# A change to a kernel

A Trainium2 kernel in raw Bass. Each change is traced through the code before it is run; then its result is given, and at the end why.

## The inputs

From the reference program:

~~~python
kernel_name = 'mk_seq_postln_d2_jaxref_r8_18b9cc'
~~~

The reference program's inputs, by name, type and shape:

~~~text
L0_attn_x: float32 [4, 1024, 128]
L0_attn_Mq: float32 [128, 512]
L0_attn_Mk: float32 [128, 512]
L0_attn_Mv: float32 [128, 128]
L0_ffn_q_w: float32 [128, 128]
L0_ffn_q_b: float32 [128]
L0_ffn_k_w: float32 [128, 64]
L0_ffn_k_b: float32 [64]
L0_ffn_v_w: float32 [128, 64]
L0_ffn_v_b: float32 [64]
L0_ffn_o_w: float32 [128, 128]
L0_ffn_o_b: float32 [128]
L0_ffn_router_w: float32 [128, 8]
L0_ffn_router_b: float32 [8]
L0_ffn_w1: float32 [8, 128, 256]
L0_ffn_b1: float32 [8, 256]
L0_ffn_w2: float32 [8, 256, 128]
L0_ffn_b2: float32 [8, 128]
L1_attn_W1: float32 [128, 128]
L1_attn_conv_w: float32 [128, 1, 3]
L1_attn_conv_b: float32 [128]
L1_attn_A: float32 [256]
L1_attn_Wb: float32 [256, 128]
L1_attn_bb: float32 [256]
L1_attn_Wc: float32 [128, 256]
L1_attn_bc: float32 [128]
L1_attn_Wd: float32 [128, 128]
L1_attn_bd: float32 [128]
L1_attn_Wdelta: float32 [256, 128]
L1_attn_bdelta: float32 [256]
L1_attn_W2: float32 [128, 128]
L1_attn_Wlast: float32 [128, 128]
L1_ffn_gate_w: float32 [8, 128]
L1_ffn_gate_b: float32 [8]
L1_ffn_w1: float32 [8, 512, 128]
L1_ffn_b1: float32 [8, 512]
L1_ffn_w2: float32 [8, 128, 512]
L1_ffn_b2: float32 [8, 128]
~~~

## The kernel

This version passes the check below. Parts that the changes do not touch are left out, as marked.

~~~python
import math
from contextlib import ExitStack
import concourse.bass as bass
import numpy as np
from concourse import mybir
F32 = mybir.dt.float32
F32R = mybir.dt.float32r
ACT = mybir.ActivationFunctionType
ALU = mybir.AluOpType
AX = mybir.AxisListType.X
ds = bass.ds
D = 128
B, S = 4, 1024
N = B * S
# ... lines 15 to 39 left out
    def sem(self, name):
        self.sems.append(self.nc.alloc_semaphore(name=name))
        return self.sems[-1]
# ... lines 43 to 271 left out
                nc.vector.memset(xT[:, 0:PAD], 0.0).then_inc(pads_zero, 1)
                dve.wait_ge(keys_in, 16)
                nc.vector.tensor_scalar(w_k[:, :, :], w_k[:, :, :], 0.125, None, ALU.mult).then_inc(keys_scaled, 1)
                nc.vector.memset(probs[:, G - 2:G, :], 0.0).then_inc(zeroed, 1)
                nc.vector.memset(scaled[:, :, :, :], 0.0).then_inc(zeroed, 1)
                nc.vector.memset(xT[:, PAD + N:PAD + N + TAIL], 0.0).then_inc(pads_zero, 1)
                nc.vector.memset(y[:, S + N:], 0.0).then_inc(pads_zero, 1)
                dve.wait_ge(constants_in, 16 * len(opening["constants"]))
                nc.vector.tensor_copy(k_init[:, :], less_one.broadcast_to([D, S])).then_inc(k_init_set, 1)
                to, ident, mean_w = centre
                nc.vector.tensor_tensor(to, ident, mean_w, ALU.subtract).then_inc(centre_made, 1)
                key_max(0, 0)
                with dve.Fori(0, TILES - HEADS_OF + 1, HEADS_OF) as first:
                    for h in range(HEADS_OF):
                        head = first + h
                        for g in range(G):
                            n = head * G + g
                            key_max(h * G + g + 1, n + 1)
                            if g == 2:
                                dve.wait_ge(mixed_done, CREDIT + head * G)
                                before = ds(PAD + (head - 1) * TILE, TILE)
                                nc.vector.tensor_tensor(y[:, ds(S + (head - 1) * TILE, TILE)], xT[:, before], mixed,
                                                        ALU.add).then_inc(y_done, 1)
                            dve.wait_ge(exp_done, CREDIT + n + 1)
                            nc.vector.reciprocal(inv[:, g:g + 1], total[:, g:g + 1]).then_inc(inv_done, 1)
                dve.wait_ge(mixed_done, CREDIT + TILES * G)
                nc.vector.tensor_tensor(y[:, S + N - TILE:S + N], xT[:, N:N + TILE], mixed,
                                        ALU.add).then_inc(y_done, 1)
            @block.gpsimd
            def _(pool):
                nc.gpsimd.memset(blank[:, :, :], 0.0).then_inc(blank_zero, 1)
                pool.wait_ge(zeroed, 2)
                pool.wait_ge(values_copied, CHUNKS)
                pool.sem_inc(scaled_done, CREDIT)
                with pool.Fori(0, B) as b:
                    with pool.Fori(0, G) as h:
                        head = b * G + h
                        for g in range(G):
                            n = head * G + g
                            pool.wait_ge(inv_done, n + 1)
                            pool.wait_ge(mixed_done, CREDIT + n - G + 1)
                            pool.sem_inc(pool_turn, 1)
                            nc.gpsimd.tensor_tensor(
                                scaled[:, g, :, :].rearrange("p j (e c) -> p j e c", c=48)[:, :, :, 0:16],
                                values[:, ds(b * G, G), 16 * g:16 * g + 16].rearrange("p (j e) d -> p j e d", e=2),
                                inv[:, g:g + 1].unsqueeze(2).unsqueeze(3).broadcast_to([TILE, G // 2, 2, 16]),
                                ALU.mult).then_inc(scaled_done, 1)
HG = 4
KPH = 4
GROUPS = 4
MAX_ROWS = 16
UNITS = S // TILE
BLOCKS_OF = 2 * GROUPS
BLOCKS_ALL = B * BLOCKS_OF
PAIRS = 16
LEAD = 6
HEADS = (2, 3, 0, 1)
PARTS_OF = 4
SPREADS = 16 * PARTS_OF * HG
class SecondTiles:
    def __init__(self, core, st, even, w_out):
        self.k, self.q, self.w_out = [even[0]], [even[1]], w_out
        self.k_init = core.sb("m_k_init", [D, S], F32R, st)
        self.v_aug = core.sb("m_v_aug", [D, GROUPS, UNITS, HG, 32], F32, st)
        self.w_group = core.sb("w_group", [D, D + 1], F32, st)
        self.w_v = core.sb("w_v4", [D, 64], F32, st)
        self.small = core.sb("small", [D, 2], F32, st)
    def add(self, core, st):
        self.k.append(core.sb("m_k1", [D, GROUPS, S], F32R, st))
        self.q.append(core.sb("m_q1", [D, GROUPS, S], F32R, st))
        self.plain = core.sb("m_plain", [D, 2, BANK], F32, st)
        self.high = core.sb("m_high", [D, S], F32R, st)
        self.low = core.sb("m_low", [D, S], F32R, st)
        self.values = core.sb("values4", [TILE, TILES, 64], F32, st)
# ... lines 346 to 358 stand in the diff
def entry_stage(core, src, dst, mean_w, tiles, bias_out):
    nc = core.nc
    CH = N // BANK
    PROJECT_AT = 4
    with ExitStack() as st:
        squared = core.sb("ln0_squared", [D, 2, BANK], F32, st)
        log_var = core.sb("ln0_log_var", [D, 2, BANK], F32, st)
        inverse = core.sb("ln0_inverse", [D, 2, BANK], F32, st)
        eps = core.sb("ln0_eps", [D, 1], F32, st)
        mean = core.ps("ln0_mean", [D, 2, BANK], st)
        var = core.ps("ln0_var", [D, 2, BANK], st)
        joint = core.ps("ln0_joint", [D, 2, BANK], st)
        acc = core.ps("ln0_values", [D, 2, BANK], st)
        eps_set = core.sem("ln0_eps_set")
        mean_done = core.sem("ln0_mean_done")
        centred = core.sem("ln0_centred")
        squared_done = core.sem("ln0_squared_done")
        var_done = core.sem("ln0_var_done")
        log_done = core.sem("ln0_log_done")
        inverse_done = core.sem("ln0_inverse_done")
        normed = core.sem("ln0_normed")
        joint_done = core.sem("ln0_joint_done")
        plain_done = core.sem("ln0_plain_done")
        high_done = core.sem("ln0_high_done")
        bias_ready = core.sem("ln0_bias_ready")
        bias_done = core.sem("ln0_bias_done")
        values_done = core.sem("ln0_values_done")
        values_taken = core.sem("ln0_values_taken")
        def tokens(c):
            return slice(c * BANK, (c + 1) * BANK)
# ... lines 389 to 396 stand in the diff
                    if c >= 2:
                        pe.wait_ge(centred, c - 1)
                    nc.tensor.matmul(mean[:, c % 2, :], mean_w, src[:, tokens(c)], start=True, stop=True).then_inc(mean_done, 1)
                def variance(c):
                    pe.wait_ge(squared_done, c + 1)
                    if c >= 2:
                        pe.wait_ge(log_done, c - 1)
                    nc.tensor.matmul(var[:, c % 2, :], mean_w, squared[:, c % 2, :],
                                     start=True, stop=True).then_inc(var_done, 1)
                def project(half):
                    pe.wait_ge(normed, half + 1)
                    nc.tensor.matmul(joint[:, half, :], tiles.w_group[:, 0:D], dst[:, tokens(half)],
                                     start=True, stop=True).then_inc(joint_done, 1)
                def value(batch):
                    pe.wait_ge(normed, 2 * batch + 2)
                    if batch == 1:
                        pe.wait_ge(bias_done, 1)
                    if batch >= 2:
                        pe.wait_ge(values_taken, batch - 1)
                    for t in range(UNITS):
                        at = batch * S + t * TILE
                        last = nc.tensor.matmul(acc[:, batch % 2, t * 64:(t + 1) * 64], dst[:, at:at + TILE], tiles.w_v[:, :],
                                                start=True, stop=True)
                    last.then_inc(values_done, 1)
                average(0)
                average(1)
                nc.tensor.matmul(acc[:, 1, 0:1], tiles.w_out[:, :], tiles.small[:, 1:2], start=True,
# ... lines 424 to 435 stand in the diff
                        value(1)
                value(2)
                value(3)
            @block.scalar
            def _(act):
                def square(c):
                    act.wait_ge(centred, c + 1)
                    if c >= 2:
                        act.wait_ge(var_done, c - 1)
                    nc.scalar.activation(squared[:, c % 2, :], dst[:, tokens(c)], ACT.Square).then_inc(squared_done, 1)
                def invert(c):
                    act.wait_ge(var_done, c + 1)
                    if c >= 2:
                        act.wait_ge(inverse_done, c - 1)
                    nc.scalar.activation(log_var[:, c % 2, :], var[:, c % 2, :], ACT.Ln, bias=eps[:, :]).then_inc(log_done, 1)
                    act.wait_ge(log_done, c + 1)
                    if c >= 2:
                        act.wait_ge(normed, c - 1)
                    nc.scalar.activation(inverse[:, c % 2, :], log_var[:, c % 2, :], ACT.Exp,
                                         scale=-0.5).then_inc(inverse_done, 1)
                def plain_copy(half):
                    act.wait_ge(joint_done, half + 1)
                    nc.scalar.activation(tiles.plain[:, half, :], joint[:, half, :], ACT.Identity,
                                         bias=tiles.w_group[:, D:D + 1]).then_inc(plain_done, 1)
                def take_values(batch):
                    act.wait_ge(values_done, batch + 1)
                    nc.scalar.activation(tiles.values[:, batch * UNITS:(batch + 1) * UNITS, :].rearrange("p t d -> p (t d)"),
                                         acc[:, batch % 2, :], ACT.Copy).then_inc(values_taken, 1)
                act.preload_act_table_set("natural_log_exp_and_others")
                act.wait_ge(eps_set, 1)
                square(0)
                square(1)
                for c in range(CH):
                    invert(c)
                    if c + 2 < CH:
                        square(c + 2)
                    if c == 2:
                        plain_copy(0)
                    if c == 3:
                        plain_copy(1)
                    if c == 6:
                        take_values(0)
                for batch in range(1, B):
                    take_values(batch)
            @block.vector
            def _(dve):
                def centre(c):
                    dve.wait_ge(mean_done, c + 1)
                    nc.vector.tensor_tensor(dst[:, tokens(c)], src[:, tokens(c)], mean[:, c % 2, :],
                                            ALU.subtract).then_inc(centred, 1)
                def scale(c):
                    dve.wait_ge(inverse_done, c + 1)
                    dve.wait_ge(squared_done, c + 1)
                    dve.wait_ge(centred, c + 1)
                    nc.vector.tensor_tensor(dst[:, tokens(c)], dst[:, tokens(c)], inverse[:, c % 2, :],
                                            ALU.mult).then_inc(normed, 1)
                nc.vector.memset(eps[:, :], EPS).then_inc(eps_set, 1)
                centre(0)
                centre(1)
                dve.wait_ge(bias_ready, 1)
                nc.vector.tensor_tensor(bias_out, tiles.small[:, 0:1], acc[:, 1, 0:1], ALU.add).then_inc(bias_done, 1)
                for c in range(CH):
                    if c + 2 < CH:
                        centre(c + 2)
                    scale(c)
            @block.gpsimd
            def _(pool):
                for half in range(2):
                    of = slice(half * BANK, (half + 1) * BANK)
                    pool.wait_ge(plain_done, half + 1)
                    nc.gpsimd.tensor_copy(tiles.high[:, of], tiles.plain[:, half, :]).then_inc(high_done, 1)
                    pool.wait_ge(high_done, half + 1)
# ... lines 508 to 514 stand in the diff
    first = n % GROUPS == 0
    last = first and number > 0
    for u in range(UNITS):
        half = 0
        for kind in "EMEEMEW" if first and u == 2 else "EMEwEMEw":
            if kind == "E":
                items.append(("E", HEADS[at % HG], u))
                at += 1
                if last and (u, at % HG) in ((4, 2), (4, 0)):
                    items.append(("XL"[at % HG // 2], None, None))
            elif kind == "M":
                items.append(("M", pair, None))
                pair += 1
            elif number == 0 and u < 2:
                continue
            elif kind == "W":
                items.append(("W", u - 2, None))
            else:
                items.append(("W", u - 2, half))
                half = 1 - half
        if last and u == 1:
            items.append(("S", None, None))
        if n in (1, 2) and u == 0 and number < BLOCKS_ALL - BLOCKS_OF:
            items.append(("P", n - 1, None))
        if n % GROUPS == 3 and number > GROUPS and u == 2:
            items.append(("R", None, None))
        if number + 1 == BLOCKS_ALL and u in (0, 3, 5, 6):
            items.append(("A  Y GZ"[u], None, None))
        if u == 6 and number + 1 < BLOCKS_ALL:
            items.append(("C", None, None))
        if last and u == 7:
            items.append(("O", None, None))
    return items
class BestTwo:
    WIDE, NARROW = 5, 6
    def __init__(self, core, room, tiles, name):
        self.nc, self.tiles, self.step, self.done = core.nc, tiles, core.sem(f"{name}_step"), 0
        self.p, self.left, self.cand, self.first, self.second = (
            room[:, n * tiles * E:(n + 1) * tiles * E].rearrange("p (t e) -> p t e", e=E) for n in range(self.WIDE))
        at = self.WIDE * tiles * E
        self.m0, self.total, self.inv, self.m1, self.m2, self.r = (
            room[:, at + n * tiles:at + (n + 1) * tiles] for n in range(self.NARROW))
    @staticmethod
    def columns(tiles):
        return tiles * (BestTwo.WIDE * E + BestTwo.NARROW)
    def then(self, instruction):
        self.done += 1
        instruction.then_inc(self.step, 1)
        self.dve.wait_ge(self.step, self.done)
    def wide(self, a):
        return a.unsqueeze(2).broadcast_to([TILE, self.tiles, E])
    def row(self, a):
        return a.unsqueeze(1).broadcast_to([TILE, self.tiles, E])
    def reduce(self, out, a, op):
        self.then(self.nc.vector.tensor_reduce(out, a, AX, op))
    def tt(self, out, a, b, op):
        self.then(self.nc.vector.tensor_tensor(out, a, b, op))
    def shift(self, dve, x, bias):
        self.dve = dve
        self.tt(x, x, self.row(bias), ALU.add)
        self.reduce(self.m0, x, ALU.max)
        self.tt(x, x, self.wide(self.m0), ALU.subtract)
    def normalize(self):
        self.reduce(self.total, self.p, ALU.add)
        self.then(self.nc.vector.reciprocal(self.inv, self.total))
        self.tt(self.p, self.p, self.wide(self.inv), ALU.mult)
    def pick(self, out, a, m, order):
        self.reduce(m, a, ALU.max)
        self.tt(self.cand, a, self.wide(m), ALU.is_equal)
        self.tt(self.cand, self.cand, self.row(order), ALU.mult)
        self.reduce(self.r, self.cand, ALU.max)
        self.tt(out, self.cand, self.wide(self.r), ALU.is_equal)
    def pick_first(self, order):
        self.pick(self.first, self.p, self.m1, order)
    def pick_second(self, order):
# ... lines 590 to 602 left out
def second_attention_stage(core, xT, tiles, ident, bias_out, mla, router, logits, weights, iota, gate, gate_dram,
# ... lines 604 to 606 left out
    BROUGHT = 16 * HG
    k, q, v_aug, plain, high, low = tiles.k, tiles.q, tiles.v_aug, tiles.plain, tiles.high, tiles.low
    w_group, w_out, values, split_done, spread = tiles.w_group, tiles.w_out, tiles.values, tiles.split_done, tiles.spread
    with ExitStack() as st:
# ... lines 611 to 615 left out
        row_max = core.sb("m_row_max", [D, 4, HG], F32, st)
        max_cols = core.sb("m_max_cols", [D, 4, HG, 32], F32R, st)
        identr = core.sb("m_ident", [D, D], F32R, st)
        probs = core.sb("m_probs", [D, SLOTS, HG, BANK], F32, st)
        log_sum = core.sb("m_log_sum", [D, BANK], F32, st)
        ready = core.sem("m_ready")
        odd_set = core.sem("m_odd_set")
        v_staged = core.sem("m_v_staged")
        ring_full = core.sem("m_ring_full")
        ring_taken = core.sem("m_ring_taken")
        pair_full = core.sem("m_pair_full")
        pair_taken = core.sem("m_pair_taken")
        q_ready = core.sem("m_q_ready")
        high_done = core.sem("m_high_done")
        row_max_done = core.sem("m_row_max_done")
        parts_hi = core.sem("m_parts_hi")
        cols_done = core.sem("m_cols_done")
        weighed = core.sem("m_weighed")
        sums_done = core.sem("m_sums_done")
        divisors_in = core.sem("m_divisors_in")
        log_done = core.sem("m_log_done")
        inverse_done = core.sem("m_inverse_done")
        ao_done = core.sem("m_ao_done")
        turn = core.sem("m_turn")
        piece_in = core.sem("m_piece_in")
        piece_hi = core.sem("m_piece_hi")
        piece_done = core.sem("m_piece_done")
        to_exp = core.sem("m_to_exp")
        room = values[:, :, :].rearrange("p t f -> p (t f)")
        best_first = BestTwo(core, room, FIRST, "m_best_first")
        best = BestTwo(core, room[:, BestTwo.columns(FIRST):], EARLY - FIRST, "m_best")
        ahead = plain[0:E, :, :].rearrange("p a n -> p (a n)")
        exped = core.sem("m_exped")
        gates_done = core.sem("m_gates_done")
        gates_turned = core.sem("m_gates_turned")
        rows_set = core.sem("m_rows_set")
        rows_written = core.sem("m_rows_written")
        x_high_done = core.sem("m_x_high_done")
        x_low_done = core.sem("m_x_low_done")
        loaded = core.sem("m_loaded")
        PIECES = 4
        SPLIT_FROM = BLOCKS_ALL - BLOCKS_OF + 1
        PIECE = 2 * BANK
        def piece(tile, n):
            return tile[:, :, :].rearrange("p g s -> p (g s)")[:, n * PIECE:(n + 1) * PIECE]
        ORDER = [second_attention_order(number) for number in range(BLOCKS_ALL)]
        IN_RING = "EPCOR"
        KINDS = ["C"]
        START = []
        UNIT_AT = {}
        for number, items in enumerate(ORDER):
            START.append(len(KINDS))
            for kind, which, u in items:
                if kind in IN_RING:
                    if kind == "E":
                        UNIT_AT[number, u] = len(KINDS)
                    elif kind in "POR":
                        UNIT_AT[number, kind] = len(KINDS)
                    KINDS.append(kind)
        BY_VECTOR = [sum(kind == "C" for kind in KINDS[:at + 1]) for at in range(len(KINDS))]
        def by_scalar(at):
            return at + 1 - BY_VECTOR[at]
        with nc.Block() as block:
            @block.tensor
            def _(pe):
                def bank(at):
                    if at >= 3:
                        if KINDS[at - 3] == "C":
                            pe.wait_ge(q_ready, BY_VECTOR[at - 3])
                        else:
                            pe.wait_ge(ring_taken, by_scalar(at - 3))
                    return ring[:, at % 3, :]
                def largest(pair):
                    number = pair // PAIRS
                    batch, n = divmod(number, BLOCKS_OF)
                    h, g = divmod(n, GROUPS)
                    if pair % PAIRS == 0 and h == 0:
                        pe.wait_ge(spread[g], SPREADS * (2 * batch + 1))
                        pe.wait_ge(tiles.first_q[g], SPREADS)
                    if pair >= 2:
                        pe.wait_ge(pair_taken, pair - 1)
                    t, a, jp = pair % PAIRS // 4, pair // 2 % 2, pair % 2
                    at = h * BANK + t * TILE
                    for m in range(2):
                        rows = slice(64 * jp + 32 * m, 64 * jp + 32 * m + 32)
                        last = nc.tensor.matmul(pairs[:, pair % 2, m, :], q[batch % 2][rows, g, at:at + TILE],
                                                k[batch % 2][rows, g, a * BANK:(a + 1) * BANK], start=True, stop=True)
                    last.then_inc(pair_full, 1)
                def columns(number, o):
                    pe.wait_ge(cols_done, number + 1)
                    for t in range(4):
                        last = nc.tensor.matmul(o[:, t * TILE:(t + 1) * TILE],
                                                max_cols[:, t, :, :].rearrange("p j c -> p (j c)"),
                                                identr[:, :], start=True, stop=True)
                    last.then_inc(ring_full, 1)
                def score(number, head, u, o):
                    batch, n = divmod(number, BLOCKS_OF)
                    if u == 0 and head == HEADS[0]:
                        pe.wait_ge(q_ready, number + 1)
                    rows = slice(32 * head, 32 * head + 32)
                    nc.tensor.matmul(o, k[batch % 2][rows, n % GROUPS, u * TILE:(u + 1) * TILE], q_max[rows, number % 2, :],
                                     start=True, stop=True).then_inc(ring_full, 1)
                def weigh(number, u, half):
                    if u < 0:
                        number, u = number - 1, u + UNITS
                    g = number % GROUPS
                    of = slice(0, BANK) if half is None else slice(half * BANK // 2, (half + 1) * BANK // 2)
                    pe.wait_ge(ring_taken, by_scalar(UNIT_AT[number, u]))
                    if g == 0 and u == 0 and number:
                        pe.wait_ge(sums_done, number // GROUPS)
                    if number % BLOCKS_OF < GROUPS and u == 0:
                        pe.wait_ge(v_staged, GROUPS * (number // BLOCKS_OF) + g + 1)
                    for j in range(HG):
                        last = nc.tensor.matmul(acc[32 * j:32 * j + 32, of], v_aug[:, g, u, j, :], probs[:, u % SLOTS, j, of],
                                                start=(g == 0 and u == 0),
                                                stop=(g == GROUPS - 1 and u == UNITS - 1 and half == 1))
                    if half != 0:
                        last.then_inc(weighed, 1)
                def project(batch, half, o):
                    at = batch * S + PAD + half * BANK
                    nc.tensor.matmul(o, w_group[:, 0:D], xT[:, at:at + BANK],
                                     start=True, stop=True).then_inc(ring_full, 1)
                def put_out(f, o):
                    pe.wait_ge(ao_done, f + 1)
                    nc.tensor.matmul(o, w_out[:, :], ao[:, :], start=True, stop=True).then_inc(ring_full, 1)
                def route(f, o):
                    pe.wait_ge(ring_taken, by_scalar(UNIT_AT[GROUPS * (f + 1), "O"]))
                    for t in range(4):
                        at = S + f * BANK + t * TILE
                        last = nc.tensor.matmul(o[:, t * E:(t + 1) * E], mla[:, at:at + TILE], router[:, 0:E],
                                                start=True, stop=True)
                    last.then_inc(ring_full, 1)
                def turn_gates():
                    pe.wait_ge(pair_taken, PAIRS * BLOCKS_ALL)
                    pe.wait_ge(gates_done, 1)
                    for c in range(ROWS_AHEAD):
                        for t in range(4):
                            last = nc.tensor.matmul(pairs[0:E, c, 0, t * TILE:(t + 1) * TILE], gate[:, 4 * c + t, :],
                                                    ident, start=True, stop=True)
                        last.then_inc(gates_turned, 1)
                for pair in range(PAIRS + LEAD):
                    largest(pair)
                    if pair == PAIRS + 3:
                        pe.wait_ge(ready, 1)
                        columns(0, ring[:, 0, :])
                for number in range(BLOCKS_ALL):
                    at = START[number]
                    for kind, which, u in ORDER[number]:
                        if kind == "M":
                            pair = PAIRS * (number + 1) + LEAD + which
                            if pair < PAIRS * BLOCKS_ALL:
                                largest(pair)
                        elif kind == "W":
                            weigh(number, which, u)
                        elif kind == "G":
                            turn_gates()
# ... lines 772 to 859 left out
            def _(dve):
# ... lines 861 to 865 left out
                def row_maxima(number):
                    halves = half_max[:, number % 2, :].rearrange("p (t a j) -> p t a j", a=2, j=HG)
# ... lines 868 to 876 left out
                nc.vector.tensor_copy(identr[:, :], ident).then_inc(turn, 1)
                nc.vector.memset(max_cols[:, :, :, :].bitcast(F32), 0.0).then_inc(turn, 1)
                nc.vector.memset(divisors[:, :], 1.0).then_inc(turn, 1)
                dve.wait_ge(turn, 3)
                dve.sem_inc(ready, 1)
                for pair in range(PAIRS + LEAD):
                    largest(pair)
                    if pair == PAIRS:
                        row_maxima(0)
                    if pair == PAIRS + 3:
                        add_columns(0, 0, 1)
                for number in range(BLOCKS_ALL):
                    at = START[number]
                    for kind, which, u in ORDER[number]:
                        if kind == "M":
                            pair = PAIRS * (number + 1) + LEAD + which
                            if pair < PAIRS * BLOCKS_ALL:
                                largest(pair)
                            if which == PAIRS - LEAD and number + 1 < BLOCKS_ALL:
                                row_maxima(number + 1)
                        elif kind == "C":
                            add_columns(number + 1, at % 3, at + 1)
                        at += kind in IN_RING
                dve.wait_ge(ring_taken, by_scalar(UNIT_AT[3 * GROUPS - 1, "R"]))
                dve.wait_ge(v_staged, GROUPS * B)
                best_first.shift(dve, logits[:, 0:FIRST, :], router[:, E:2 * E])
                dve.sem_inc(to_exp, 1)
                dve.wait_ge(exped, 1)
                best_first.normalize()
                best_first.pick_first(iota[:, E:2 * E])
                best_first.pick_second(iota[:, E:2 * E])
                best_first.gates(gate[:, 0:FIRST, :])
                dve.sem_inc(gates_done, 1)
                dve.wait_ge(ring_taken, by_scalar(UNIT_AT[BLOCKS_ALL - 1, "R"]))
                best.shift(dve, logits[:, FIRST:EARLY, :], router[:, E:2 * E])
                dve.sem_inc(to_exp, 1)
                dve.wait_ge(exped, 2)
                best.normalize()
                best.pick_first(iota[:, E:2 * E])
                best.pick_second(iota[:, E:2 * E])
                best.gates(gate[:, FIRST:EARLY, :])
            @block.sync
            def _(sp):
                for g in range(1, GROUPS):
                    spread_group(sp, tiles, 0, g, (0,), spread[g])
                for g in range(GROUPS):
                    sp.dma_start(k[1][:, g, :].bitcast(F32), tiles.k_init[:, :].bitcast(F32)).then_inc(odd_set, 16)
                    sp.dma_start(q[1][:, g, :].bitcast(F32), xT[:, PAD + N:PAD + N + S]).then_inc(odd_set, 16)
                sp.wait_ge(odd_set, 16 * 2 * GROUPS)
                for batch in range(1, B):
                    sp.wait_ge(split_done, 2 * batch + 2)
                    for g in range(GROUPS):
                        spread_group(sp, tiles, batch, g, (0, 1), spread[g])
                for g in range(GROUPS):
                    sp.wait_ge(spread[g], SPREADS * (2 * B - 1))
                for n in range(PIECES):
                    if n:
                        sp.wait_ge(piece_done, n)
                    sp.dma_start(plain[:, :, :].rearrange("p a n -> p (a n)"), weights[n]).then_inc(piece_in, 16)
                sp.wait_ge(piece_in, 16 * PIECES)
                for to, at in loads:
                    sp.dma_start(to, at).then_inc(loaded, 16)
                for c in range(ROWS_AHEAD):
                    sp.wait_ge(rows_set, c + 1)
                    sp.dma_start(gate_dram[:, c * BANK:(c + 1) * BANK],
                                 ahead[:, c * BANK:(c + 1) * BANK]).then_inc(rows_written, 16)
                sp.wait_ge(rows_written, 16 * ROWS_AHEAD)
                sp.wait_ge(loaded, 16 * len(loads))
            @block.gpsimd
            def _(pool):
                def stage_values(g, batch):
                    nc.gpsimd.tensor_copy(v_aug[:, g, :, :, KPH * g:KPH * g + KPH],
                                          values[:, batch * UNITS:(batch + 1) * UNITS, 4 * HG * g:4 * HG * (g + 1)]
                                          .rearrange("p t (j f) -> p t j f", f=KPH)).then_inc(v_staged, 1)
                def split(batch, half, number):
                    of = slice(half * BANK, (half + 1) * BANK)
                    pool.wait_ge(ring_taken, by_scalar(UNIT_AT[number, "P"]))
                    for g in range(GROUPS):
                        pool.wait_ge(spread[g], (2 * batch - 1) * SPREADS)
                        pool.wait_ge(tiles.first_q[g], SPREADS)
                    nc.gpsimd.tensor_copy(high[:, of], plain[:, half, :]).then_inc(high_done, 1)
                    pool.wait_ge(high_done, 2 * batch - 2 + half + 1)
                    nc.gpsimd.tensor_tensor(low[:, of], plain[:, half, :], high[:, of].bitcast(F32),
                                            ALU.subtract).then_inc(split_done, 1)
                def largest(number):
                    pool.wait_ge(row_max_done, number + 1)
                    nc.gpsimd.tensor_copy(max_cols[:, :, :, MAX_ROWS], row_max[:, :, :]).then_inc(parts_hi, 1)
                    pool.wait_ge(parts_hi, number + 1)
                    nc.gpsimd.tensor_tensor(max_cols[:, :, :, MAX_ROWS + 1], row_max[:, :, :],
                                            max_cols[:, :, :, MAX_ROWS].bitcast(F32),
                                            ALU.subtract).then_inc(cols_done, 1)
                def split_weights(n):
                    whole = plain[:, :, :].rearrange("p a n -> p (a n)")
                    pool.wait_ge(piece_in, 16 * (n + 1))
                    if n == 0:
                        pool.wait_ge(ring_taken, by_scalar(UNIT_AT[BLOCKS_ALL - BLOCKS_OF - 1, UNITS - 1]))
                    nc.gpsimd.tensor_copy(piece(q[0], n), whole).then_inc(piece_hi, 1)
                    pool.wait_ge(piece_hi, n + 1)
                    nc.gpsimd.tensor_tensor(piece(k[0], n), whole, piece(q[0], n).bitcast(F32),
                                            ALU.subtract).then_inc(piece_done, 1)
                def bring_divisors(f):
                    pool.wait_ge(sums_done, f + 1)
                    if f:
                        pool.wait_ge(log_done, f)
                    for j in range(HG):
                        pool.dma_start(divisors[32 * j:32 * j + 16, :],
                                       sums[32 * j + 16:32 * j + 32, f % 2, :]).then_inc(divisors_in, 16)
                def normalize(f):
                    pool.wait_ge(inverse_done, f + 1)
                    nc.gpsimd.tensor_tensor(ao[:, :], sums[:, f % 2, :], inverse[:, :], ALU.mult).then_inc(ao_done, 1)
                spread_group(pool, tiles, 0, 1, (1,), tiles.first_q[1])
                for g in range(GROUPS):
                    stage_values(g, 0)
                pool.wait_ge(ready, 1)
                largest(0)
                for g in (2, 3):
                    spread_group(pool, tiles, 0, g, (1,), tiles.first_q[g])
                for number in range(BLOCKS_ALL):
                    batch, n = divmod(number, BLOCKS_OF)
                    if n in (1, 2) and batch + 1 < B:
                        split(batch + 1, n - 1, number)
                    if n == 0 and batch:
                        pool.wait_ge(weighed, UNITS * number)
                        stage_values(GROUPS - 1, batch)
                    if n > GROUPS and batch + 1 < B:
                        pool.wait_ge(weighed, UNITS * number)
                        stage_values(n - 1 - GROUPS, batch + 1)
                    if n % GROUPS == 0 and number:
                        bring_divisors(number // GROUPS - 1)
                        normalize(number // GROUPS - 1)
                    if number + 1 < BLOCKS_ALL:
                        largest(number + 1)
                    if 0 <= number - SPLIT_FROM < PIECES:
                        split_weights(number - SPLIT_FROM)
                nc.gpsimd.drain()
                pool.wait_ge(x_high_done, 1)
                nc.gpsimd.tensor_tensor(x_first[:, 1, :], mla[:, S:S + BANK], x_first[:, 0, :].bitcast(F32),
                                        ALU.subtract).then_inc(x_low_done, 1)
def experts_stage(core, x_in, w1, b1, w2, b2, gate, ident, gates, rows, gate_dram, x_first, x_parts, blocks, residual, scale,
                  y, logits, router, iota, retired, sums, divisors, inverse, ao, w_out, bias_out):
    nc = core.nc
    U = E * blocks
    CH = N // BANK
    UNITS = CH * U
    R = 6
    HI_LATE = 2
    LAG = 5
    PARTS = ((0, 0), (0, 1), (1, 0))
    PIECES = 4
    LAST = slice(N - BANK, N)
    with ExitStack() as st:
        up = core.ps("e_up", [D, R, BANK], st)
        acc = core.ps("e_acc", [D, 2, BANK], st)
        gated = core.sb("e_gated", [D, R, BANK], F32, st)
        g_parts = core.sb("e_g_parts", [D, 2, R, BANK], F32R, st)
        partial = core.sb("e_partial", [D, BANK], F32, st)
        gate_in = [core.sem(f"e_gate_in{n}") for n in range(2 * E)]
        written = [core.sem(f"e_written{c}") for c in range(CH)]
# ... lines 1035 to 1067 left out
        with nc.Block() as block:
            @block.sync
            def _(sp):
                for c in range(CH):
# ... lines 1072 to 1085 left out
            def _(pe):
# ... lines 1087 to 1114 left out
                def turn_gates(c):
                    pe.wait_ge(taken, c - 1)
                    if c == CH - 1:
# ... lines 1118 to 1132 left out
                for n in range(UNITS + LAG):
# ... lines 1134 to 1141 left out
                    if n % U == 10 and ROWS_AHEAD <= n // U + 1 < CH:
                        turn_gates(n // U + 1)
            @block.scalar
            def _(act):
# ... lines 1146 to 1155 left out
                def high_x(c):
                    if c >= 3:
                        act.wait_ge(up_done, (c - 1) * U)
                    if c == CH - 1:
# ... lines 1160 to 1169 left out
                for n in range(UNITS + HI_LATE):
# ... lines 1171 to 1176 left out
                    if n % U == 6 and n // U + 1 < CH:
                        high_x(n // U + 1)
                    if n % U == 11 and ROWS_AHEAD <= n // U + 1 < CH:
# ... lines 1180 to 1241 left out
            def _(pool):
# ... lines 1243 to 1253 left out
                for n in range(UNITS):
                    low_part(n)
                    if n % U == 9 and n // U + 1 < CH:
# ... lines 1257 to 1259 left out
def norm_convolution_stage(core, src, y, turn_w, router, mean_w, w, vecs, xa, loads):
    nc = core.nc
    CH = N // BANK
# ... lines 1263 to 1265 left out
    with ExitStack() as st:
# ... lines 1267 to 1294 left out
        with nc.Block() as block:
# ... lines 1296 to 1301 left out
            def _(pe):
# ... lines 1303 to 1324 left out
                for c in range(CH):
                    variance(c)
                    if c + 2 < CH:
# ... lines 1328 to 1330 left out
                project(CH - 1)
            @block.scalar
            def _(act):
# ... lines 1334 to 1356 left out
                for c in range(CH):
                    invert(c)
                    if c + 2 < CH:
# ... lines 1360 to 1365 left out
            def _(dve):
# ... lines 1367 to 1394 left out
                for c in range(CH):
# ... lines 1396 to 1407 left out
def scan_stage(core, x, xa, w, vecs, ident, y):
# ... lines 1409 to 1414 left out
    with ExitStack() as st:
# ... lines 1416 to 1462 left out
        def part(h):
# ... lines 1464 to 1468 left out
        with nc.Block() as block:
            @block.tensor
            def _(pe):
# ... lines 1472 to 1481 left out
                def outs(b, h):
# ... lines 1483 to 1488 left out
                    for g in range(2):
                        last = nc.tensor.matmul(bank(b, 0, h), w[:, WC_AT + g, :], state[:, g, b % 2, part(h)],
                                                start=False, stop=(g == 1))
                    last.then_inc(out_ready, 1)
                def residuals(b):
                    for h in range(2):
# ... lines 1495 to 1497 left out
                        nc.tensor.matmul(bank(b, 1, h), w[:, W2_AT, :], out[:, b % 2, part(h)], start=True,
# ... lines 1499 to 1524 left out
            def _(act):
# ... lines 1526 to 1562 left out
                def take_out(b, h):
                    act.wait_ge(out_ready, 2 * b + h + 1)
                    nc.scalar.activation(out[:, b % 2, part(h)], bank(b, 0, h), ACT.Identity,
# ... lines 1566 to 1602 left out
            def _(dve):
# ... lines 1604 to 1636 left out
                def gate(b):
                    for h in range(2):
# ... lines 1639 to 1641 left out
                        nc.vector.tensor_tensor(gated[:, h, :], out[:, b % 2, part(h)], res[:, h, :],
                                                ALU.mult).then_inc(gated_done, 1)
                def finish(b, h):
                    dve.wait_ge(last_ready, 2 * b + h + 1)
                    nc.vector.tensor_tensor(y[:, half_of(b, h)], out[:, b % 2, part(h)], bank(b, 2, h),
# ... lines 1647 to 1665 left out
def place_stage(core, src, turn_w, mean_w, router, order, records, slots, scratch, tile_expert, tile_base, loads,
# ... lines 1667 to 1672 left out
    before, resets = order[:, 0:D], order[:, D:D + E * (PER_BATCH + 1)]
# ... lines 1674 to 1677 left out
    with ExitStack() as st:
# ... lines 1679 to 1733 left out
        with nc.Block() as block:
# ... lines 1735 to 1817 left out
            def _(dve):
                done = [0]
                def then(instruction):
                    done[0] += 1
                    instruction.then_inc(step, 1)
                    dve.wait_ge(step, done[0])
# ... lines 1824 to 1923 left out
def sorted_experts_stage(core, scratch, placed, first_rows, tile_expert, tile_base, w1, w2, b2, ident, out, records):
# ... lines 1925 to 1931 left out
    with ExitStack() as st:
# ... lines 1933 to 1957 left out
        high_done = core.sem("f_high_done")
# ... lines 1959 to 1969 left out
        with nc.Block() as block:
# ... lines 1971 to 1981 left out
            def _(pe):
# ... lines 1983 to 1989 left out
                def up(t):
                    pe.wait_ge(xs_done, t // PER + 1)
                    pe.wait_ge(fetched, t + 1)
                    if t >= 2:
                        pe.wait_ge(low_done, t - 1)
                        pe.wait_ge(high_done, t - 1)
# ... lines 1996 to 2001 left out
                def down(t):
# ... lines 2003 to 2006 left out
                    for f in range(HIDDEN):
                        if f == BY_ACT:
                            pe.wait_ge(high_done, t + 1)
# ... lines 2010 to 2071 left out
            def _(dve):
                def fetch(t):
                    e = dve.value_load(tile_expert[0:1, t:t + 1], min_val=0, max_val=E - 1)
                    if t >= SLOTS:
                        dve.wait_ge(low_done, t - SLOTS + 1)
                        dve.wait_ge(high_done, t - SLOTS + 1)
# ... lines 2078 to 2087 left out
                def activate(t):
# ... lines 2089 to 2096 left out
                    last.then_inc(high_done, 1)
# ... lines 2098 to 2163 left out
        core = Core(nc, stack)
# ... lines 2165 to 2254 left out
def layouts(inp):
# ... lines 2256 to 2264 left out
    for head in range(16):
        at = 32 * (head % HG) + KPH * (head // HG)
# ... lines 2267 to 2272 left out
    v_init = np.zeros((1, GROUPS, UNITS, HG, 32), np.float32)
# ... lines 2274 to 2306 left out
    return {
# ... lines 2308 to 2322 left out
        "v_init": v_init.reshape(1, GROUPS * UNITS * HG * 32),
# ... lines 2324 to 2340 left out
~~~

## The check

Each version is built for the chip and then run in the instruction-level simulator with its race detector on. The run must end, and the outputs must be finite and agree with the reference within bounds. A version can fail by a data race, a semaphore race, a deadlock, NaN or inf, wrong values, a read of memory that it has not written, or a refusal by the build. The simulator fills memory that was never written with NaN and refuses most reads of bytes that still belong to an earlier tile.

## Change 1, to the kernel above

~~~diff
--- before.py
+++ after.py
@@ -346,13 +346,13 @@
         self.split_done = core.sem("m_split_done")
         self.spread = [core.sem(f"m_spread{g}") for g in range(GROUPS)]
         self.first_q = [core.sem(f"m_first_q{g}") for g in range(GROUPS)]
-def spread_group(engine, tiles, batch, g, kinds, done):
+def spread_group(engine, tiles, batch, g, kinds, done, parts=range(PARTS_OF), heads=range(HG)):
     high, low = tiles.high, tiles.low
-    for part in range(PARTS_OF):
+    for part in parts:
         for kind in kinds:
             to = (tiles.k, tiles.q)[kind][batch % 2]
             src = ((high, low)[part % 2], (high, low)[part // 2])[kind]
-            for j in range(HG):
+            for j in heads:
                 row, at = 64 * kind + 16 * g + KPH * j, 32 * j + KPH * part
                 engine.dma_start(to[at:at + KPH, g, :].bitcast(F32),
                                  src[row:row + KPH, :].bitcast(F32)).then_inc(done, 16)
@@ -389,8 +389,11 @@
         with nc.Block() as block:
             @block.sync
             def _(sp):
+                sp.wait_ge(high_done, 2)
+                spread_group(sp, tiles, 0, 0, (0,), tiles.spread[0], parts=(0, 2))
                 sp.wait_ge(tiles.split_done, 2)
-                spread_group(sp, tiles, 0, 0, (0,), tiles.spread[0])
+                spread_group(sp, tiles, 0, 0, (0,), tiles.spread[0], parts=(1, 3))
+                spread_group(sp, tiles, 0, 0, (1,), tiles.first_q[0], parts=(3,), heads=(2, 3))
             @block.tensor
             def _(pe):
                 def average(c):
@@ -424,12 +427,12 @@
                                  stop=True).then_inc(bias_ready, 1)
                 for c in range(CH):
                     variance(c)
-                    if c + 2 < CH:
-                        average(c + 2)
                     if c == 2:
                         project(0)
                     if c == 3:
                         project(1)
+                    if c + 2 < CH:
+                        average(c + 2)
                     if c == 5:
                         value(0)
                     if c == 7:
@@ -508,7 +511,8 @@
                     nc.gpsimd.tensor_tensor(tiles.low[:, of], tiles.plain[:, half, :], tiles.high[:, of].bitcast(F32),
                                             ALU.subtract).then_inc(tiles.split_done, 1)
                 pool.wait_ge(tiles.split_done, 2)
-                spread_group(pool, tiles, 0, 0, (1,), tiles.first_q[0])
+                spread_group(pool, tiles, 0, 0, (1,), tiles.first_q[0], parts=(0, 1, 2))
+                spread_group(pool, tiles, 0, 0, (1,), tiles.first_q[0], parts=(3,), heads=(0, 1))
 def second_attention_order(number):
     items, pair, at = [], 0, 0
     n = number % BLOCKS_OF
~~~

### Trace

1. The diff, hunk by hunk.
- Hunk 1: `spread_group` gains `parts` and `heads`, defaulting to the old ranges. It touches `tiles.k`, `tiles.q`, `high`, `low` and `done`.
- Hunk 2: the sync block of `entry_stage` waits on `high_done` 2 and issues k parts 0, 2. After `split_done` 2 it issues k parts 1, 3, and also q part 3, heads 2, 3, counted on `first_q[0]`.
- Hunk 3: in the tensor loop `average(c + 2)` moves behind `project(0)` and `project(1)`. It touches PSUM `mean`, `joint` and semaphores `mean_done`, `centred`, `normed`, `joint_done`.
- Hunk 4: the gpsimd block issues q parts 0, 1, 2 for all heads and part 3 for heads 0, 1 only, on `first_q[0]`.

2. Hunk 1, other callers. `spread_group(sp, tiles, 0, g, (0,), spread[g])`, `spread_group(sp, tiles, batch, g, (0, 1), spread[g])` and the pool calls on `first_q[1..3]` pass six arguments. The defaults are `range` objects, which can be iterated repeatedly, so these calls still give 4 parts × 4 heads per kind.

3. Hunk 2, which source do the early DMAs read? For kind 0, `src = (high, low)[part % 2]`. Part 0 gives `high`, part 2 gives `high`, parts 1 and 3 give `low`. With g = 0, `row = 4j`, so rows 0:4, 4:8, 8:12, 12:16 of `high`, all 1024 columns, are read by the eight early DMAs. None of them reads `low`.

4. Is `high` complete at `high_done` 2? The name is local: `high_done = core.sem("ln0_high_done")` in `entry_stage`, a different semaphore from `m_high_done` of the later stage. Its only printed increments are `tensor_copy(tiles.high[:, of], tiles.plain[:, half, :]).then_inc(high_done, 1)` for half 0 (columns 0:512, value 1) and half 1 (columns 512:1024, value 2). The increment rides on the writing instruction. The Trainium skill, page GPSIMD Engine Reference, states that such an instruction completes only when all eight cores are done and the writes have landed in SBUF. Value 2 needs both copies, so `sp.wait_ge(high_done, 2)` covers every byte read. The wait has one way to be met; the pool's own waits at 1 and 2 only observe the same count.

5. What runs beside the early DMAs? Pool's half-1 `tensor_tensor(tiles.low[:, of], tiles.plain[...], tiles.high[:, of]...)` reads `high` and writes `low`. On `high` this is read beside read. The next writer of `high` is `split` in the second stage, behind `pool.wait_ge(spread[g], (2 * batch - 1) * SPREADS)` and `pool.wait_ge(tiles.first_q[g], SPREADS)`. For batch 1 both are 256, the full counts of step 7, so every reader has finished before the overwrite.

6. Destination of the early DMAs. `at = 32j + 4·part`: part 0 writes partitions 0:4, 32:36, 64:68, 96:100 of `k[0][:, 0, :]`, part 2 writes 8:12, 40:44, 72:76, 104:108. Parts 1 and 3 write 4:8 and 12:16 plus 32j, disjoint from these. `k[0]` is `even[0]`; its earlier writers and readers are in left-out lines. The printed lines show that the new wait moves the first write earlier by one pool instruction, the half-1 subtract, whose operands are `low`, `plain` and `high`. That instruction's own precondition is `high_done` 2, so the old `split_done` 2 ordered nothing about `k[0]` that `high_done` 2 does not.

7. Counts. `SPREADS = 16 * 4 * 4 = 256`.
- `spread[0]`: 8 + 8 DMAs × 16 = 256, as before. `largest(0)` waits `SPREADS * (2*0 + 1)` = 256. Batch 1 adds 32 DMAs = 512, giving 768 = 256 × 3. The last batch gives 256 × 7.
- `first_q[0]`: pool 3 × 4 + 2 = 14 DMAs, sync 2 DMAs, 16 × 16 = 256. Both printed waits on it are at 256.
Pairs (part, j) for q: (0..2, 0..3), (3, 0), (3, 1) from pool; (3, 2), (3, 3) from sync. All sixteen appear once, so no q row is left unwritten or written twice.

8. Can a shared semaphore be met early? The Trainium skill, page DMA: Bandwidth & Descriptors, warns that with several DMAs on one semaphore an intermediate count says nothing about which bytes landed. Here 256 is the sum of every increment `first_q[0]` ever gets, from either queue, so only all sixteen completions reach it. For `spread[0]`, could batch-1 DMAs fill the 256? They follow `sp.wait_ge(split_done, 4)`, which needs `split(1, ·)`, which itself waits on `spread[0]` 256. One difference stands: `first_q[0]` is now raised from both a software-descriptor queue and a hardware-descriptor queue. The Trainium skill does not say that this is refused; it describes both as +1 writes adding to 16 per DMA, and the totals above hold on that account. The DMAs are plain F32 to F32 copies with no cast, legal on the sync queue.

9. The moved q DMAs. Kind 1, part 3: `(high, low)[3 // 2]` = `low`, rows 72:76 and 76:80, to partitions 76:80 and 108:112 of `q[0][:, 0, :]`. They follow `sp.wait_ge(tiles.split_done, 2)`, raised by the two subtracts that write `low`.

10. Hunk 3, can the new order deadlock? PE order: average 0, 1, bias, var0, avg2, var1, avg3, var2, project0, avg4, var3, project1, avg5, var4, avg6, var5, avg7, value0, var6, var7, value1, value2, value3. DVE order: centre 0, 1, bias, centre2, scale0, centre3, scale1, centre4, scale2, and on.
- project0 waits `normed` 1 = scale0. Ahead of scale0 is centre2 (`mean_done` 3, avg2, already issued); scale0 needs `inverse_done` 1, from invert0 after var0. Nothing needs avg4.
- project1 waits `normed` 2 = scale1, behind centre3 (avg3) and invert1 (var1). Both precede it on PE.
- ACT: invert2, square4, plain_copy0. invert2 waits `var_done` 3 and `normed` 1. square4 waits `centred` 5, hence avg4, which follows project0, which is free. plain_copy0 waits `joint_done` 1, already raised.
- var3 waits `squared_done` 4: square3 sits after invert1 and needs centre3 only. invert3 waits `normed` 2; square5 needs centre5, behind scale2 (invert2) and avg5, behind project1.
- From c = 4 the order is the old one; c = 6, 7 issue no average.
No wait points at a later instruction of its own chain.

11. Hunk 3, banks. `average` keeps `pe.wait_ge(centred, c - 1)`: avg4 writes `mean[:, 0, :]` after `centred` 3, the read by centre2. `project` writes `joint[:, half, :]` once per half, read after `joint_done`. The averages keep their relative order, so `mean_done` c + 1 still names chunk c. The head of `average` is not printed and is unchanged. No wait was removed.

12. Weighing. The sources, counts, coverage and wait chains all close. The riskiest new access is the early read of `high` by k parts 0 and 2, closed by `sp.wait_ge(high_done, 2)`. The residual risk is the two-queue use of `first_q[0]`, closed on count by the waits at 256. The forecast is a pass.

Verdict before the run: it passes the check (chance of passing: 85 in 100).

### Result

The version failed with a semaphore race.

~~~text
SemaphoreRace: SP (I-1644) increments semaphore 137:m_first_q0 from 224 to 240 and is not ordered after Pool (I-1901)'s wait for it >= 224, which can be met by Pool (I-1874) (incremented it to 16), Pool (I-1875) (incremented it to 32), Pool (I-1876) (incremented it to 48), Pool (I-1877) (incremented it to 64), Pool (I-1878) (incremented it to 80), Pool (I-1879) (incremented it to 96), Pool (I-1880) (incremented it to 112), Pool (I-1881) (incremented it to 128), Pool (I-1882) (incremented it to 144), Pool (I-1883) (incremented it to 160), Pool (I-1884) (incremented it to 176), Pool (I-1885) (incremented it to 192), Pool (I-1886) (incremented it to 208), Pool (I-1887) (incremented it to 224) and also by Pool (I-1875) (incremented it to 32), Pool (I-1876) (incremented it to 48), Pool (I-1877) (incremented it to 64), Pool (I-1878) (incremented it to 80), Pool (I-1879) (incremented it to 96),
~~~

## Trying a fix

The message sets SP's increment of `m_first_q0` from 224 to 240 against a Pool wait for at least 224; its list of increments is cut. No printed line waits for 224, but Pool issues 3 * 4 + 2 = 14 DMAs there, 14 * 16 = 224, so that wait is likely one for Pool's own DMAs. The `parts=(3,), heads=(2, 3)` call on sync adds 2 * 16 = 32 from a second engine. Those increments can stand in for Pool's, and nothing orders them after the wait. Each semaphore needs one issuing engine. SP already owns `spread[0]`, so its two q DMAs move there without a new semaphore: `spread[0]` starts at 288, `first_q[0]` ends at 224. The printed waits in `largest`, `split` and the sync block must follow.

~~~diff
--- before.py
+++ after.py
@@ -329,4 +329,5 @@
 PARTS_OF = 4
 SPREADS = 16 * PARTS_OF * HG
+MOVED = (32, 0, 0, 0)
 class SecondTiles:
     def __init__(self, core, st, even, w_out):
@@ -394,5 +395,5 @@
                 sp.wait_ge(tiles.split_done, 2)
                 spread_group(sp, tiles, 0, 0, (0,), tiles.spread[0], parts=(1, 3))
-                spread_group(sp, tiles, 0, 0, (1,), tiles.first_q[0], parts=(3,), heads=(2, 3))
+                spread_group(sp, tiles, 0, 0, (1,), tiles.spread[0], parts=(3,), heads=(2, 3))
             @block.tensor
             def _(pe):
@@ -695,6 +696,6 @@
                     h, g = divmod(n, GROUPS)
                     if pair % PAIRS == 0 and h == 0:
-                        pe.wait_ge(spread[g], SPREADS * (2 * batch + 1))
-                        pe.wait_ge(tiles.first_q[g], SPREADS)
+                        pe.wait_ge(spread[g], SPREADS * (2 * batch + 1) + MOVED[g])
+                        pe.wait_ge(tiles.first_q[g], SPREADS - MOVED[g])
                     if pair >= 2:
                         pe.wait_ge(pair_taken, pair - 1)
@@ -933,5 +934,5 @@
                         spread_group(sp, tiles, batch, g, (0, 1), spread[g])
                 for g in range(GROUPS):
-                    sp.wait_ge(spread[g], SPREADS * (2 * B - 1))
+                    sp.wait_ge(spread[g], SPREADS * (2 * B - 1) + MOVED[g])
                 for n in range(PIECES):
                     if n:
@@ -957,6 +958,6 @@
                     pool.wait_ge(ring_taken, by_scalar(UNIT_AT[number, "P"]))
                     for g in range(GROUPS):
-                        pool.wait_ge(spread[g], (2 * batch - 1) * SPREADS)
-                        pool.wait_ge(tiles.first_q[g], SPREADS)
+                        pool.wait_ge(spread[g], (2 * batch - 1) * SPREADS + MOVED[g])
+                        pool.wait_ge(tiles.first_q[g], SPREADS - MOVED[g])
                     nc.gpsimd.tensor_copy(high[:, of], plain[:, half, :]).then_inc(high_done, 1)
                     pool.wait_ge(high_done, 2 * batch - 2 + half + 1)
~~~

`first_q[0]` is now raised by Pool alone, to 224, and `spread[0]` by SP alone: 288 after the first stage, then 512 more per batch, 1824 at the end. All printed waits name these totals, so none leaves out an unordered increment. The risk is a wait on either semaphore in a left-out line, which could then stall or race, or a second fault behind the first, such as the early DMAs into `k[0]`. Both seem unlikely. Chance of passing: 85 in 100.

The patched version passed the check.

The patched version passes, which bears out separating the engines' counts; it was not run on a chip. The patch cures the fault and keeps both SP copies and the early k copies. The printed consumers already waited on both semaphores, so no overlap is given up. "Each semaphore needs one issuing engine" is too strong as a general rule: ordered increments by compute instructions of two engines are safe. That the 224 wait is for Pool's own DMAs remains a guess.

## Why change 1 failed

An increment that a wait for at least a count leaves out is safe when it is ordered after the wait or after the increments that the wait counted. The message applies this rule; the SP copies had neither order.

Before the change only Pool raised `first_q[0]`, so a wait for Pool's own copies likely stood at the full 256.

The Trainium skill, page DMA: Bandwidth & Descriptors, states that a partial count on a shared semaphore can pass early. It differs from the message's steps of 16: an SP DMA on k engines posts 16 − k at issue. The wait could therefore pass early on a chip (not run). Harm is unclear: the printed consumers waited for 256, and what the unprinted wait guards is not shown.

The trace in hindsight. Step 8 reached the place and closed it wrongly: "Here 256 is the sum of every increment `first_q[0]` ever gets, from either queue". The sum is right, but the step assumed that the two printed waits were the only ones. It then took the absence of a stated refusal as support for the two-queue use. Step 12 repeated this as "closed on count by the waits at 256".

The wait at 224 is not printed. The printed code did show that every `spread[g]` is raised by SP alone and every `first_q[g]` by Pool alone, and that the change broke this split, leaving Pool's share below the total. That should have stayed open as a semaphore risk. The patched version restores the split.

Step 8's "both as +1 writes" is also inexact: on the SP queue the sequencer writes 16 − k at once. Step 11's "The head of `average` is not printed" is false: the diff's context prints `def average(c):` and the listing goes on with its `if c >= 2:`. Step 10's "needs centre3 only" leaves out `square(3)`'s wait on `var_done` 2, which `invert(1)` has already met. Neither slip bears on the failure. The counts in steps 3, 6, 7 and 9 hold, and the run of the patched version showed no second fault.

To carry over. When a change moves some of an engine's DMAs to another engine's queue but keeps their completion semaphore, compare the first engine's own total with the semaphore's full sum. A wait at that partial total, printed or not, can be met by the other queue's increments, unless those are ordered after the wait or after the increments that it counts. Matching the printed waits to the grand total does not close this.
